# A change to a kernel

A Trainium2 kernel in raw Bass. Each change is traced through the code before it is run; then its result is given, and at the end why.

## The inputs

From the reference program:

~~~python
kernel_name = 'mk_flamingo_gated_d1_seqx_r8_8a0301'
~~~

The reference program's inputs, by name, type and shape:

~~~text
x: float32 [128, 64, 128]
ctx_1024: float32 [128, 64, 128]
g_xattn: float32 [1]
g_ffn: float32 [1]
L0_xattn_W_q: float32 [128, 128]
L0_xattn_b_q: float32 [128]
L0_xattn_W_k: float32 [128, 128]
L0_xattn_b_k: float32 [128]
L0_xattn_W_v: float32 [128, 128]
L0_xattn_b_v: float32 [128]
L0_xattn_W_o: float32 [128, 128]
L0_xattn_b_o: float32 [128]
L0_ffn_w_red: float32 [128, 16]
L0_ffn_wg: float32 [8, 16]
L0_ffn_W1: float32 [8, 128, 256]
L0_ffn_b1: float32 [8, 256]
L0_ffn_W2: float32 [8, 256, 128]
L0_ffn_b2: float32 [8, 128]
~~~

## The kernel

This version passes the check below. Parts that the changes do not touch are left out, as marked.

~~~python
from contextlib import ExitStack
import concourse.bass as bass
from concourse import mybir
ALU = mybir.AluOpType
ACT = mybir.ActivationFunctionType
F32 = mybir.dt.float32
BF16 = mybir.dt.bfloat16
U32 = mybir.dt.uint32
I32 = mybir.dt.int32
AX_X = mybir.AxisListType.X
P = 128
D = 128
H = 16
DK = D // H
S = 64
B = 128
N = B * S
UNIT = P
CU = 4
CT = CU * UNIT
NC_ = N // CT
NU = N // UNIT
# ... lines 23 to 26 left out
EPS = 1e-5
ISC = float(DK) ** -0.5
NE = 8
GD = 16
HID = 256
HH = HID // P
# ... lines 33 to 38 stand in the diff
    with es:
        def sb(name, shape, dt=F32):
            return es.enter_context(nc.sbuf_tensor(name, shape, dt))
        def pb(name, shape, dt=F32):
            return es.enter_context(nc.psum_tensor(name, shape, dt))
        def sem(name):
            return es.enter_context(nc.semaphore(name))
        x_t = x.rearrange("(t two) s d -> (two s) t d", two=2)
        c_t = ctx_in.rearrange("(t two) s d -> (two s) t d", two=2)
        out_rows = out.rearrange("b s d -> (b s) d")
        records = nc.dram_tensor("records", [NT * P, RW], F32, kind="Internal").ap()
        ident = sb("ident", [P, P])
        w16 = sb("w16", [P, 2, G, GH, HR])
        wv = sb("wv", [P, D])
        wo = sb("wo", [P, 2, CJ, D])
        b16 = sb("b16", [P, 2, G])
# ... lines 55 to 61 stand in the diff
        ksum = sb("ksum", [P, 32])
        mhalf = sb("mhalf", [P, CU])
        tri = sb("tri", [P, P], BF16)
# ... lines 65 to 72 stand in the diff
        wred = sb("wred", [P, GD])
        wredT = sb("wredT", [GD, P])
        wgs = sb("wgs", [NE, GD])
        wg2 = sb("wg2", [NE, GD])
        wgn = sb("wgn", [NE, GD])
# ... lines 78 to 84 stand in the diff
        XR = sb("XR", [P, NU, RW])
        X = XR[:, :, 0:D]
        XC = [sb(f"XC{i}", [P, CU, D]) for i in range(2)]
        C = [sb(f"C{i}", [P, CU, D]) for i in range(2)]
        st = sb("st", [P, CU, 6])
# ... lines 90 to 96 stand in the diff
        Q16 = [sb(f"Q16{i}", [P, G, CT]) for i in range(2)]
        qb = sb("qb", [P, G, CT], BF16)
        kT = [sb(f"kT{i}", [P, G, CT]) for i in range(2)]
        kb = sb("kb", [P, G, CT], BF16)
        Kd = [sb(f"Kd{i}", [P, G, GH, CT], BF16) for i in range(2)]
        Qd = [sb(f"Qd{i}", [P, G, GH, CT]) for i in range(2)]
        V = [sb(f"V{i}", [P, CU, H, 32]) for i in range(2)]
        mx = sb("mx", [P, CU, G, GH, HR])
# ... lines 105 to 116 stand in the diff
        w2 = kd0[:, NE * HID:2 * NE * HID].rearrange("p (e m c) -> p e m c", e=NE, m=HH)
        b2r = kd1[:, 0:NE * D].rearrange("p (e c) -> p e c", e=NE)
        qd0 = Qd[0][:, :, :, :].rearrange("p g h t -> p (g h t)")
        rr = [qd0[:, RW * i:RW * i + RW] for i in range(NB)]
        at = RW * NB
        fo = [qd0[:, at + D * i:at + D * i + D] for i in range(NB)]
        at += D * NB
        ft, fx, fxT = ([qd0[:, at + D * (2 * k + i):at + D * (2 * k + i) + D] for i in range(2)] for k in range(3))
        at += 6 * D
        w1s = [qd0[:, at + HID * i:at + HID * i + HID] for i in range(2)]
        at += 2 * HID
        fh = [qd0[:, at + HID * i:at + HID * i + HID].rearrange("p (m t) -> p m t", m=HH) for i in range(2)]
        cmpt = Qd[1][:, 0, 0:2, :].rearrange("p a b -> p (a b)")[:, 0:NT * NE].rearrange("p (t e) -> p t e", e=NE)
        oh = (Qd[1][:, 1, 0, :].bitcast(BF16))[:, 0:NU * NE].rearrange("p (u e) -> p u e", e=NE)
        s2p = [pb(f"s2p{i}", [P, 512]) for i in range(2)]
        s1p = [pb(f"s1p{i}", [P, 512]) for i in range(2)]
        pvp = pb("pvp", [P, 512])
        m0 = pb("m0", [P, 512])
        m1 = pb("m1", [P, 512])
        m2 = pb("m2", [P, 512])
        w_in = sem("w_in")
        memset_done = sem("memset_done")
        x_in = [sem(f"x_in{i}") for i in range(2)]
# ... lines 140 to 153 left out
        xb_ok = sem("xb_ok")
# ... lines 155 to 162 left out
        k_sb = sem("k_sb")
# ... lines 164 to 167 left out
        mx_ok = sem("mx_ok")
        mT_ps = sem("mT_ps")
        s2_ps = sem("s2_ps")
        pt_ok = sem("pt_ok")
        pv_ps = sem("pv_ps")
        rec_ok = sem("rec_ok")
        ot_ok = sem("ot_ok")
        o_ps = sem("o_ps")
        x1_ok = sem("x1_ok")
# ... lines 177 to 181 left out
        wgn_ok = sem("wgn_ok")
        wgT_ok = sem("wgT_ok")
        wc_ok = sem("wc_ok")
        chain = sem("chain")
        pchain = sem("pchain")
        gs1 = sem("gs1")
# ... lines 188 to 193 stand in the diff
        g_lg = sem("g_lg")
        g_lgv = sem("g_lgv")
        diff_ok = sem("diff_ok")
        ex_ok = sem("ex_ok")
        oh_ok = sem("oh_ok")
        cnt_ps = sem("cnt_ps")
# ... lines 200 to 207 left out
        f_w = sem("f_w")
        f_h = sem("f_h")
        f_g = sem("f_g")
        f_o = sem("f_o")
        f_t = sem("f_t")
        f_out = sem("f_out")
# ... lines 214 to 236 stand in the diff
            with eng.Fori(1, NT // NB, 1) as i:
                for q in range(NB):
                    step(NB * i + q, q, 2, True)
            for k in range(NT, NT + 2):
                step(k, k % NB, 3 if k > NT else 2, False)
        block = es.enter_context(nc.Block())
        @block.sync
        def _(sp):
            sp.wait_ge(memset_done, 1)
            sp.dma_start(wq[:, :], W_q).then_inc(w_in, 16)
            sp.dma_start(wk[:, :], W_k).then_inc(w_in, 16)
            sp.dma_start(wv[:, :], W_v).then_inc(w_in, 16)
            for i, b_ in enumerate((b_q, b_k)):
                sp.dma_start(brow[:, i, :, :, 0:DK], b_.rearrange("(o g h d) -> o g h d", o=1, g=G, h=GH)).then_inc(w_in, 16)
            for b in range(2):
                for j in range(CJ):
                    r = 32 * j + HR * b
                    sp.dma_start(wo[r:r + DK, b], W_o.rearrange("(j g d) n -> j d g n", j=CJ, g=4)[j]).then_inc(w_in, 16)
            sp.dma_start(bv[:, :], b_v.rearrange("(o n) -> o n", o=1).to_broadcast([P, D])).then_inc(w_in, 16)
            sp.dma_start(bo[:, :], b_o.rearrange("(o n) -> o n", o=1).to_broadcast([P, D])).then_inc(w_in, 16)
            sp.dma_start(gx[:, :], g_xattn.rearrange("(o n) -> o n", o=1).to_broadcast([P, 1])).then_inc(w_in, 16)
            sp.dma_start(gf[:, :], g_ffn.rearrange("(o n) -> o n", o=1).to_broadcast([P, 1])).then_inc(w_in, 16)
            sp.dma_start(wred[:, :], w_red).then_inc(w_in, 16)
            sp.dma_start(wgs[:, :], wg).then_inc(w_in, 16)
            sp.dma_start(b1s[:, :], b1.rearrange("e (m p) -> (e m) p", m=HH)).then_inc(w_in, 16)
# ... lines 262 to 273 stand in the diff
                        sp.wait_ge(memset_done, 2)
                    if not isinstance(s, int) or s >= 2:
                        sp.wait_ge(s1_ps, 2 * CU * (s - 1))
                    sp.wait_ge(kb_ok, 2 * s + 2)
                    for g in range(G):
# ... lines 279 to 284 stand in the diff
            for e in range(NE):
                sp.dma_start(w2[:, e], W2.rearrange("e (m p) c -> e p m c", m=HH)[e]).then_inc(we_in, 16)
            sp.dma_start(kd1[:, 0:NE * D],
                         b2.rearrange("(o e) c -> o (e c)", o=1).to_broadcast([P, NE * D])).then_inc(we_in, 16)
            sp.wait_ge(rec_out, 16 * NU)
            sp.wait_ge(g_lgv, NC_)
            def load(i, q):
                if not isinstance(i, int):
                    sp.wait_ge(scat[q], (i - q) * (16 // NB))
                sp.dma_start(rr[q], records[bass.ds(P * i, P), :]).then_inc(r_in[q], 16)
            for q in range(NB):
                load(q, q)
            with sp.Fori(1, NT // NB, 1) as k:
                for q in range(NB):
                    load(NB * k + q, q)
            for q in range(NB):
                sp.wait_ge(scat[q], 16 * (NT // NB))
        @block.gpsimd
        def _(pool):
            nc.gpsimd.memset(brow[:, :, :, :, :], 0.0).then_inc(pool_step, 1)
            nc.gpsimd.memset(one[:, :], 1.0)
            nc.gpsimd.memset(mhalf[:, :], -0.5)
# ... lines 307 to 309 left out
            nc.gpsimd.memset(ident[:, :], 0.0).then_inc(pool_step, 1)
            pool.wait_ge(pool_step, 2)
            nc.gpsimd.affine_select(out=ident[:, :], in_=ident[:, :], compare_op=ALU.not_equal, fill=1.0, base=0,
                                    pattern=[[-1, P]], channel_multiplier=1).then_inc(setup_p, 1)
            nc.gpsimd.memset(V[0][:, :, :, :], 0.0)
            nc.gpsimd.memset(V[1][:, :, :, :], 0.0).then_inc(setup_p, 1)
# ... lines 316 to 330 left out
            nc.gpsimd.iota(tile_i[:, :], pattern=[[1, NT]], base=0, channel_multiplier=0)
            nc.gpsimd.iota(token[:, :], pattern=[[P, NU]], base=0, channel_multiplier=1).then_inc(pchain, 1)
# ... lines 333 to 335 left out
            nc.gpsimd.tensor_copy(tile_no[:, :], tile_i[:, :])
            nc.gpsimd.tensor_copy(XR[:, :, R_ID].bitcast(I32), token[:, :])
            nc.gpsimd.memset(blank[:, R_ID:R_ID + 1].bitcast(I32), N).then_inc(pchain, 1)
            pool.wait_ge(pchain, 2)
            pool.dma_start(records.rearrange("(t p) w -> p t w", p=P),
                           blank[:, :].rearrange("p (o w) -> p o w", o=1).to_broadcast([P, NT, RW])).then_inc(fill_ok, 16)
            pool.wait_ge(nrm_ok, 1)
            nc.gpsimd.tensor_tensor(nrm[:, 1:2], nrm[:, 0:1], nrm[:, 3:4], ALU.pow).then_inc(nrm_ok, 1)
            pool.wait_ge(setup_a, 1)
            pool.wait_ge(w_in, 16 * NW)
            nc.gpsimd.tensor_scalar(tgbo[:, :], bo[:, :], tg[:, 0:1], None, ALU.mult).then_inc(pool_step, 1)
            pool.wait_ge(pool_step, 3)
            def norm(c, p):
                pool.wait_ge(stats, c + 1)
                nc.gpsimd.tensor_tensor(rstd[:, :], ve[:, :], mhalf[:, :], ALU.pow).then_inc(rstd_ok, 1)
                pool.wait_ge(rstd_ok, c + 1)
                if not isinstance(c, int) or c >= 1:
                    pool.wait_ge(xT_ps, c)
                settle(pool)
                for u in range(CU):
                    i = nc.gpsimd.tensor_scalar(xn[:, u, :], XC[p][:, u, :],
                                                mv[:, u, 0:1], rstd[:, u:u + 1], ALU.subtract, ALU.mult)
                i.then_inc(xn_ok, 1)
                for u in range(CU):
# ... lines 360 to 377 stand in the diff
            for u in range(NU):
                nc.gpsimd.indirect_dma_start(out=records, out_offset=bass.IndirectOffsetOnAxis(ap=pos[:, u:u + 1], axis=0),
                                             in_=XR[:, u, :], in_offset=None).then_inc(rec_out, 16)
            def scatter(i, q):
                pool.wait_ge(f_out, i + 1)
                settle(pool)
                nc.gpsimd.indirect_dma_start(
                    out=out_rows, out_offset=bass.IndirectOffsetOnAxis(ap=rr[q][:, R_ID:R_ID + 1].bitcast(U32), axis=0),
# ... lines 386 to 391 left out
        def _(act):
# ... lines 393 to 396 left out
            nc.scalar.activation(b16[:, 1, :], m0[:, G:2 * G], ACT.Copy).then_inc(setup_a, 1)
            act.wait_ge(setup_a, 3)
            nc.scalar.activation(tgf[:, :], gf[:, :], ACT.Tanh).then_inc(setup_a, 1)
            def exp(s, u):
                c = s - 2
                for g in range(G):
                    act.wait_ge(s2_ps, 2 * CU * c + 2 * u + g + 1)
                    if u < 2:
                        if not isinstance(s, int) or s >= 3:
                            act.wait_ge(pv_ps, CU * c + u - 1)
                    else:
# ... lines 408 to 416 stand in the diff
                if attend:
                    exp(s, 0)
                if proj:
                    if not isinstance(s, int) or s >= 1:
                        act.wait_ge(kd_in[1 - p], kd_count(s, p))
                    for g, m in enumerate((m0, m1)):
                        act.wait_ge(k_ps, 2 * s + g + 1)
                        nc.scalar.activation(kb[:, g, :], m[:, :], ACT.Identity, bias=b16[:, 1, g:g + 1]).then_inc(kb_ok, 1)
                if attend:
                    for u in range(1, CU):
                        exp(s, u)
                if proj:
                    for g, m in enumerate((m0, m1)):
                        nc.scalar.activation(kT[p][:, g, :], m[:, :], ACT.Identity, bias=b16[:, 1, g:g + 1]).then_inc(k_sb, 1)
                if peak:
                    if isinstance(s, int) and s == 1:
                        act.wait_ge(hm_ok, 3)
                    act.wait_ge(qm_ok, 2 * s)
                    for h in range(GH):
                        a = nc.scalar.activation(Qd[1 - p][:, 1, h, :], Q16[1 - p][:, 1, :], ACT.Copy, scale=hmask[:, h:h + 1])
                    a.then_inc(qd_a, 1)
                if proj:
                    for g, m in enumerate(s1p):
# ... lines 440 to 463 stand in the diff
                    i, p = k - 1, 1 - q % 2
                    e = act.value_load(eid[0:1, bass.ds(i, 1)], min_val=0, max_val=NE - 1)
                    act.wait_ge(f_h, i + 1)
                    if not isinstance(i, int) or i >= 2:
                        act.wait_ge(f_o, i - 1)
                    for m in range(HH):
                        a = nc.scalar.activation(fh[p][:, m, :], s1p[p][:, P * m:P * m + P], ACT.Gelu,
                                                 bias=b1c[:, bass.ds(e, 1), m])
# ... lines 472 to 474 left out
        def _(dve):
# ... lines 476 to 482 left out
            nc.vector.tensor_copy(w16[:, 0, :, :, 0:DK], wq[:, :].rearrange("p (g h d) -> p g h d", g=G, h=GH))
            nc.vector.tensor_copy(w16[:, 1, :, :, 0:DK], wk[:, :].rearrange("p (g h d) -> p g h d", g=G, h=GH)).then_inc(setup_v, 1)
            def stat(c, p):
                dve.wait_ge(x_in[p], 16 * (c // 2) + 16 if isinstance(c, int) else 8 * (c - p) + 16)
                if not isinstance(c, int) or c >= 1:
                    dve.wait_ge(xn_ok, c)
                for u in range(CU):
                    i = nc.vector.bn_stats(st[:, u, :], XC[p][:, u, :])
                i.then_inc(stat_step, 1)
                dve.wait_ge(stat_step, 2 * c + 1)
                settle(dve)
                for u in range(CU):
                    i = nc.vector.bn_aggr(mv[:, u, :], st[:, u, :])
                i.then_inc(stat_step, 1)
                dve.wait_ge(stat_step, 2 * c + 2)
                nc.vector.tensor_scalar_add(ve[:, :], mv[:, :, 1], EPS).then_inc(stats, 1)
            def peak_of(s, u):
                for g in range(G):
                    dve.wait_ge(s1_ps, 2 * CU * (s - 1) + 2 * u + g + 1)
                    if u == 0 and g == 0 and (not isinstance(s, int) or s >= 2):
                        dve.wait_ge(mT_ps, 2 * s - 2)
                    nc.vector.tensor_reduce(mx[:, u, g, :, DK], s1p[g][:, :].rearrange("p (h k) -> p h k", h=GH),
                                            AX_X, ALU.max).then_inc(mx_ok, 1)
            def norm_of(s, u):
                n = CU * (s - 2) + u
                dve.wait_ge(pv_ps, n + 1)
                nc.vector.reciprocal(rec[:, :], pvp[:, CJ * S:2 * CJ * S]).then_inc(rec_ok, 1)
                dve.wait_ge(rec_ok, n + 1)
                if u >= 2 or not isinstance(s, int) or s >= 3:
                    dve.wait_ge(o_ps, n - 1)
                nc.vector.tensor_tensor(OT[u % 2][:, :, :].rearrange("p g q -> p (g q)"), pvp[:, 0:CJ * S], rec[:, :],
                                        ALU.mult).then_inc(ot_ok, 1)
            def x1_of(s, u):
                n = CU * (s - 2) + u
                dve.wait_ge(o_ps, n + 1)
                dve.wait_ge(xb_ok, s - 1)
                xu = X[:, bass.ds(n, 1), :].rearrange("p o d -> p (o d)")
                nc.vector.scalar_tensor_tensor(out=xu, in0=m2[:, 0:D], scalar=tg[:, 0:1], in1=xu,
                                               op0=ALU.mult, op1=ALU.add).then_inc(x1_ok, 1)
            vc = [0]
            def link(i):
                vc[0] += 1
                i.then_inc(chain, 1)
                dve.wait_ge(chain, vc[0])
            nc.vector.memset(nrm[:, 3:4], 0.5)
            link(nc.vector.tensor_tensor(wg2[:, :], wgs[:, :], wgs[:, :], ALU.mult))
            nc.vector.tensor_reduce(nrm[:, 0:1], wg2[:, :], AX_X, ALU.add).then_inc(nrm_ok, 1)
            dve.wait_ge(nrm_ok, 2)
            link(nc.vector.tensor_scalar_max(nrm[:, 2:3], nrm[:, 1:2], 1e-4))
            link(nc.vector.reciprocal(nrm[:, 0:1], nrm[:, 2:3]))
# ... lines 533 to 549 stand in the diff
                    norm_of(s, 1)
                    x1_of(s, 0)
                if peak:
                    peak_of(s, 2)
                    peak_of(s, 3)
                if proj and (not isinstance(s, int) or s + 1 < NC_):
                    stat(s + 1, 1 - p)
                if attend:
                    norm_of(s, 2)
                    x1_of(s, 1)
                if peak:
                    for g, m in enumerate(s1p):
                        dve.wait_ge(mT_ps, 2 * (s - 1) + g + 1)
                        nc.vector.tensor_tensor(Q16[1 - p][:, g, :], Q16[1 - p][:, g, :], m[:, :],
                                                ALU.subtract).then_inc(qm_ok, 1)
                    dve.wait_ge(qm_ok, 2 * s - 1)
                    if isinstance(s, int) and s == 1:
                        dve.wait_ge(hm_ok, 3)
                    for h in range(GH):
                        i = nc.vector.tensor_scalar(Qd[1 - p][:, 0, h, :], Q16[1 - p][:, 0, :], hmask[:, h:h + 1], None, ALU.mult)
                    i.then_inc(qd_v, 1)
                if attend:
                    norm_of(s, 3)
                    x1_of(s, 2)
                if proj:
# ... lines 575 to 578 left out
                if attend:
                    x1_of(s, 3)
                if proj:
                    dve.wait_ge(v_ps, s + 1)
                    if isinstance(s, int) and s < 2:
                        dve.wait_ge(setup_p, 2)
                    for b in range(2):
                        r = slice(S * b, S * b + S)
                        i = nc.vector.tensor_tensor(
                            V[p][r, :, :, HR * b:HR * b + DK],
# ... lines 589 to 620 stand in the diff
            def wide(ap):
# ... lines 622 to 629 stand in the diff
            link(nc.vector.reciprocal(col(3), col(1)))
            link(nc.vector.tensor_tensor(col(4), col(2), col(3), ALU.mult))
            dve.wait_ge(setup_a, 4)
            nc.vector.tensor_scalar(XR[:, :, R_GATE], col(4), tgf[:, 0:1], None, ALU.mult).then_inc(gate_ok, 1)
            link(nc.vector.tensor_tensor(ky, ex, wide(col(2)), ALU.is_equal))
            link(nc.vector.tensor_tensor(ky, ky, per_expert(rank[:, :]), ALU.mult))
            link(nc.vector.tensor_reduce(col(5), ky, AX_X, ALU.max))
            nc.vector.tensor_tensor(oh[:, :, :], ky, wide(col(5)), ALU.is_equal).then_inc(oh_ok, 1)
            dve.wait_ge(cnt_ps, 2)
            nc.vector.tensor_copy(tot, m1[:, :].rearrange("p (u e) -> p u e", e=NE))
            link(nc.vector.tensor_copy(ta, m1[:, :].rearrange("p (u e) -> p u e", e=NE)))
            a, b, k = ta, tb, 1
            while k < NU:
                nc.vector.tensor_copy(b[:, 0:k, :], a[:, 0:k, :])
                link(nc.vector.tensor_tensor(b[:, k:NU, :], a[:, k:NU, :], a[:, 0:NU - k, :], ALU.add))
                a, b, k = b, a, 2 * k
            tl = lambda n: col(6 + n)[:, 0:NE]
            link(nc.vector.tensor_scalar_add(tl(0).bitcast(I32), a[:, NU - 1, :], float(P - 1)))
            link(nc.vector.tensor_single_scalar(tl(1).bitcast(I32), tl(0).bitcast(I32), 7, ALU.arith_shift_right))
            nc.vector.tensor_copy(tl(2), tl(1).bitcast(I32))
            link(nc.vector.tensor_copy(tl(3), tl(1).bitcast(I32)))
            c, d, k = 3, 4, 1
            while k < NE:
                nc.vector.tensor_copy(tl(d)[:, 0:k], tl(c)[:, 0:k])
                link(nc.vector.tensor_tensor(tl(d)[:, k:NE], tl(c)[:, k:NE], tl(c)[:, 0:NE - k], ALU.add))
                c, d, k = d, c, 2 * k
            link(nc.vector.tensor_tensor(tl(5), tl(c), tl(2), ALU.subtract))
            link(nc.vector.tensor_scalar_mul(tl(5), tl(5), float(P)))
            link(nc.vector.tensor_tensor(b, a, tot, ALU.subtract))
            link(nc.vector.tensor_tensor(b, b, per_expert(tl(5)), ALU.add))
            link(nc.vector.tensor_tensor(b, m0[:, :].rearrange("p (u e) -> p u e", e=NE), b, ALU.add))
            link(nc.vector.tensor_tensor(b, b, oh[:, :, :], ALU.mult))
            link(nc.vector.tensor_reduce(col(1), b, AX_X, ALU.add))
            nc.vector.tensor_copy(pos[:, :], col(1)).then_inc(pos_ok, 1)
            link(nc.vector.tensor_tensor(
# ... lines 665 to 668 left out
            nc.vector.tensor_scalar_min(eid[:, :], cnt, float(NE - 1)).then_inc(eid_ok, 1)
            dve.wait_ge(eid_ok, 1)
            dve.wait_ge(we_in, 16 * (2 + NE))
            def ft_norm(i, q):
# ... lines 673 to 679 left out
                nc.vector.tensor_scalar(fx[p], rr[q][:, 0:D], rr[q][:, R_MEAN:R_MEAN + 1], rr[q][:, R_RSTD:R_RSTD + 1],
                                        ALU.subtract, ALU.mult).then_inc(f_xn, 1)
            def ft_copy(i, q):
# ... lines 683 to 686 left out
                nc.vector.tensor_copy(fxT[p], s2p[p][:, 0:P]).then_inc(f_xT, 1)
            def stage(i, q):
# ... lines 689 to 692 left out
                nc.vector.tensor_copy(w1s[p], w1[:, bass.ds(e, 1), :].rearrange("p o h -> p (o h)")).then_inc(f_w, 1)
            def ft_out(i, q):
# ... lines 695 to 697 left out
                nc.vector.tensor_tensor(ft[p], (m0, m1)[p][:, 0:D], b2r[:, bass.ds(e, 1), :].rearrange("p o c -> p (o c)"),
                                        ALU.add).then_inc(f_t, 1)
# ... lines 700 to 702 left out
                nc.vector.scalar_tensor_tensor(out=fo[q], in0=ft[p], scalar=rr[q][:, R_GATE:R_GATE + 1],
                                               in1=rr[q][:, 0:D], op0=ALU.mult, op1=ALU.add).then_inc(f_out, 1)
# ... lines 705 to 725 left out
        def _(pe):
            pe.wait_ge(setup_p, 1)
            pe.wait_ge(w_in, 16 * NW)
            for g in range(2 * G):
                i = nc.tensor.matmul(m0[:, g:g + 1], brow[0:1, g // G, g % G].rearrange("p h r -> p (h r)"), one[0:1, 0:1],
                                     start=(g == 0), stop=True, skip_group_check=True)
            i.then_inc(setup_t, 1)
            nc.tensor.transpose(s1p[0][:, 0:NE * HH], b1s[:, :], ident[0:NE * HH, 0:NE * HH])
            nc.tensor.transpose(m1[0:GD, 0:P], wred[:, :], ident[:, :]).then_inc(setup_t, 1)
            pe.wait_ge(wgn_ok, 1)
            nc.tensor.transpose(m2[0:GD, 0:NE], wgn[:, :], ident[0:NE, 0:NE]).then_inc(setup_t, 1)
            pe.wait_ge(wgT_ok, 2)
            nc.tensor.matmul(pvp[:, 0:NE], wredT[:, :], wgT[:, :], start=True, stop=True).then_inc(setup_t, 1)
# ... lines 739 to 741 left out
            def scores2(s, u, p):
                for g in range(G):
                    n = 2 * CU * (s - 2) + 2 * u + g
                    if u or not isinstance(s, int) or s >= 3:
                        pe.wait_ge(pt_ok, n - 1)
                    if u == 0:
                        pe.wait_ge(qd_a if g else qd_v, s - 1)
                    for b in range(2):
                        t = slice(UNIT * u + S * b, UNIT * u + S * b + S)
                        i = nc.tensor.matmul(s2p[g][S * b:S * b + S, :].rearrange("p (h q) -> p h q", h=GH),
                                             kT[p][:, g, t], Qd[p][:, g, :, t], start=True, stop=True)
                    i.then_inc(s2_ps, 1)
            def scores1(s, u, p):
                for g in range(G):
                    n = 2 * CU * (s - 1) + 2 * u + g
                    if u or not isinstance(s, int) or s >= 2:
                        pe.wait_ge(mx_ok, n - 1)
                    for b in range(2):
                        t = slice(UNIT * u + S * b, UNIT * u + S * b + S)
                        i = nc.tensor.matmul(s1p[g][S * b:S * b + S, :].rearrange("p (h q) -> p h q", h=GH),
                                             qb[:, g, t], Kd[p][:, g, :, t], start=True, stop=True)
                    i.then_inc(s1_ps, 1)
            def values(s, u, p):
                n = CU * (s - 2) + u
                pe.wait_ge(pt_ok, 2 * n + 2)
                if u == 0:
                    pe.wait_ge(v_sb, s - 1)
                if u or not isinstance(s, int) or s >= 3:
                    pe.wait_ge(ot_ok, n)
                for j in range(CJ):
                    nc.tensor.matmul(pvp[32 * j:32 * j + 32, CJ * S:2 * CJ * S], ksum[:, :],
                                     PT[u % 2][:, 4 * j:4 * j + 4, :].rearrange("p h q -> p (h q)"),
                                     start=True, stop=False, skip_group_check=True)
                for g in range(4):
                    for j in range(CJ):
                        i = nc.tensor.matmul(pvp[32 * j:32 * j + 32, S * g:S * g + S], V[p][:, u, 4 * j + g, :],
                                             PT[u % 2][:, 4 * j + g, :], start=False, stop=(g == 3), skip_group_check=True)
                i.then_inc(pv_ps, 1)
            def project_out(s, u):
                n = CU * (s - 2) + u
                pe.wait_ge(ot_ok, n + 1)
                if u or not isinstance(s, int) or s > 2:
                    pe.wait_ge(x1_ok, n)
                for g in range(4):
                    for b in range(2):
# ... lines 787 to 793 stand in the diff
                        pe.wait_ge(v_sb, s)
                    for u in range(CU):
                        i = nc.tensor.transpose(m0[:, UNIT * u:UNIT * u + UNIT], xn[:, u, :], ident[:, :])
                    i.then_inc(xT_ps, 1)
                    pe.wait_ge(c_in[p], 16 * (s // 2) + 16 if isinstance(s, int) else 8 * (s - p) + 16)
                    for u in range(CU):
                        i = nc.tensor.transpose(m1[:, UNIT * u:UNIT * u + UNIT], C[p][:, u, :], ident[:, :])
                    i.then_inc(cT_ps, 1)
                if attend:
                    scores2(s, 0, p)
                if peak:
# ... lines 805 to 807 left out
                if proj:
                    pe.wait_ge(xT_sb, s + 1)
                    pe.wait_ge(cT_sb, s + 1)
                    for g, m in enumerate((m0, m1)):
                        nc.tensor.matmul(m[:, :], w16[:, 1, g].rearrange("p h r -> p (h r)"), cT[:, :], start=True,
                                         stop=True).then_inc(k_ps, 1)
                if attend:
                    scores2(s, 1, p)
                    values(s, 0, p)
                if peak:
                    scores1(s, 1, 1 - p)
                if attend:
# ... lines 820 to 822 left out
                if peak:
                    scores1(s, 2, 1 - p)
                if attend:
                    scores2(s, 3, p)
                if peak:
                    scores1(s, 3, 1 - p)
                if attend:
                    values(s, 2, p)
                    project_out(s, 1)
                if peak:
                    pe.wait_ge(mx_ok, 2 * CU * s)
                    for g, m in enumerate(s1p):
                        for u in range(CU):
                            i = nc.tensor.transpose(m[:, UNIT * u:UNIT * u + UNIT],
                                                    mx[:, u, g].rearrange("p h r -> p (h r)"), ident[:, :])
                        i.then_inc(mT_ps, 1)
                if attend:
                    values(s, 3, p)
                if proj:
                    for g, m in enumerate(s1p):
                        if peak:
# ... lines 844 to 849 stand in the diff
                    pe.wait_ge(k_sb, 2 * s + 2)
                    for u in range(CU):
                        i = nc.tensor.matmul(m0[:, D * u:D * u + D], cT[:, UNIT * u:UNIT * u + UNIT], wv[:, :],
                                             start=(u == 0), stop=(u == CU - 1), skip_group_check=True)
# ... lines 854 to 883 stand in the diff
            pe.wait_ge(eid_ok, 1)
            pe.wait_ge(we_in, 16 * (2 + NE))
            def tstep(k, q, head, tail):
                p = q % 2
                if tail:
                    pe.wait_ge(f_xn, k + 1)
                    if not isinstance(k, int) or k >= 2:
                        pe.wait_ge(f_xT, k - 1)
                    nc.tensor.transpose(s2p[p][:, 0:P], fx[p], ident[:, :]).then_inc(f_tr, 1)
                if head >= 1 and (tail or k == NT):
# ... lines 894 to 896 left out
                    if not isinstance(i, int) or i >= 2:
                        pe.wait_ge(f_g, i - 1)
                    for m in range(HH):
                        j = nc.tensor.matmul(s1p[r][:, P * m:P * m + P], w1s[r][:, P * m:P * m + P], fxT[r],
                                             start=(m == 0), stop=(m == HH - 1), skip_group_check=True)
                    j.then_inc(f_h, 1)
                if head >= 2:
                    i = k - 2
                    e = pe.value_load(eid[0:1, bass.ds(i, 1)], min_val=0, max_val=NE - 1)
                    pe.wait_ge(f_g, i + 1)
                    if not isinstance(i, int) or i >= 2:
                        pe.wait_ge(f_t, i - 1)
                    for m in range(HH):
                        j = nc.tensor.matmul((m0, m1)[p][:, 0:D], fh[p][:, m, :],
                                             w2[:, bass.ds(e, 1), m, :].rearrange("p o c -> p (o c)"),
                                             start=(m == 0), stop=(m == HH - 1))
# ... lines 913 to 932 left out
~~~

## The check

Each version is built for the chip and then run in the instruction-level simulator with its race detector on. The run must end, and the outputs must be finite and agree with the reference within bounds. A version can fail by a data race, a semaphore race, a deadlock, NaN or inf, wrong values, a read of memory that it has not written, or a refusal by the build. The simulator fills memory that was never written with NaN and refuses most reads of bytes that still belong to an earlier tile.

## Change 1, to the kernel above

~~~diff
--- before.py
+++ after.py
@@ -33,6 +33,7 @@
 NT = N // P + NE
 RW = D + 4
 R_RSTD, R_MEAN, R_GATE, R_ID = D, D + 1, D + 2, D + 3
+GL = 2 * D
 NB = 8
 def gated_block(nc, x, ctx_in, g_xattn, g_ffn, W_q, b_q, W_k, b_k, W_v, b_v, W_o, b_o, w_red, wg, W1, b1, W2, b2, out):
     es = ExitStack()
@@ -55,7 +56,6 @@
         hmask = sb("hmask", [P, GH])
         one = sb("one", [1, 1])
         bv = sb("bv", [P, D])
-        bo = sb("bo", [P, D])
         tgbo = sb("tgbo", [P, D])
         gx = sb("gx", [P, 1])
         tg = sb("tg", [P, 1])
@@ -65,8 +65,6 @@
         ones = sb("ones", [P, P], BF16)
         rank = sb("rank", [P, NE])
         tile_no = sb("tile_no", [P, NT])
-        tile_i = sb("tile_i", [P, NT], I32)
-        token = sb("token", [P, NU], I32)
         blank = sb("blank", [P, RW])
         tgf = sb("tgf", [P, 1])
         gf = sb("gf", [P, 1])
@@ -78,7 +76,6 @@
         wgT = sb("wgT", [GD, NE])
         nrm = sb("nrm", [NE, 4])
         wc = sb("wc", [P, NE])
-        b1s = sb("b1s", [NE * HH, P])
         b1c = sb("b1c", [P, NE, HH])
         eid = sb("eid", [P, NT], I32)
         pos = sb("pos", [P, NU], U32)
@@ -90,7 +87,12 @@
         mv = sb("mv", [P, CU, 2])
         ve = sb("ve", [P, CU])
         rstd = sb("rstd", [P, CU])
-        shift = sb("shift", [P, CU])
+        gst = sb("gst", [P, CU, 6])
+        gmv = sb("gmv", [P, CU, 2])
+        gve = sb("gve", [P, CU])
+        grstd = sb("grstd", [P, CU])
+        wmean = sb("wmean", [GD, 2])
+        lg = sb("lg", [P, NU, NE])
         xn = sb("xn", [P, CU, D])
         xT = sb("xT", [P, CT])
         cT = sb("cT", [P, CT])
@@ -105,12 +107,13 @@
         PT = [sb(f"PT{i}", [P, H, S]) for i in range(2)]
         rec = sb("rec", [P, CJ * S])
         OT = [sb(f"OT{i}", [P, CJ, S]) for i in range(2)]
-        lg, ex, ky, ta = (V[0][:, i].rearrange("p h r -> p (h r)").rearrange("p (u e) -> p u e", e=NE) for i in range(CU))
+        ex, ky, ta, _ = (V[0][:, i].rearrange("p h r -> p (h r)").rearrange("p (u e) -> p u e", e=NE) for i in range(CU))
         tb, pf, tot, cmpb = (V[1][:, i].rearrange("p h r -> p (h r)").rearrange("p (u e) -> p u e", e=NE) for i in range(CU))
-        wq, wk = (PT[0][:, 2 * i:2 * i + 2, :].rearrange("p h q -> p (h q)") for i in range(2))
+        wq, wk, bo, b1s = (PT[0][:, 2 * i:2 * i + 2, :].rearrange("p h q -> p (h q)") for i in range(4))
+        b1s = b1s[0:NE * HH, :]
+        tile_i, token = eid, pos[:, :].bitcast(I32)
         brow = PT[1][0:1, 0:2 * P // 32, :].rearrange("p h q -> p (h q)").rearrange("p (i g h r) -> p i g h r", i=2, g=G, h=GH)
         small = PT[0][:, :, :].rearrange("p h q -> p (h q)")
-        gT = [xT, cT]
         kd0 = Kd[0][:, :, :, :].rearrange("p g h t -> p (g h t)").bitcast(F32)
         kd1 = Kd[1][:, :, :, :].rearrange("p g h t -> p (g h t)").bitcast(F32)
         w1 = kd0[:, 0:NE * HID].rearrange("p (e h) -> p e h", e=NE)
@@ -188,6 +191,7 @@
         g_stat = sem("g_stat")
         g_rstd = sem("g_rstd")
         g_xn = sem("g_xn")
+        g_cp = sem("g_cp")
         g_pay = sem("g_pay")
         g_tr = sem("g_tr")
         g_xT = sem("g_xT")
@@ -214,23 +218,19 @@
         scat = [sem(f"scat{i}") for i in range(NB)]
         NW = 5 + 2 * CJ + 3 + 4
         def steps(eng, step):
+            def at(s):
+                step(s, s % 2, s < NC_, 1 <= s <= NC_, 2 <= s <= NC_ + 1, s >= 3)
             for s in range(4):
-                step(s, s % 2, s < NC_, s >= 1, s >= 2)
+                at(s)
             with eng.Fori(2, NC_ // 2 - 1, 1) as i:
                 for p in range(2):
-                    step(2 * i + p, p, True, True, True)
-            for s in range(NC_ - 2, NC_ + 2):
-                step(s, s % 2, s < NC_, s < NC_ + 1, True)
+                    step(2 * i + p, p, True, True, True, True)
+            for s in range(NC_ - 2, NC_ + 3):
+                at(s)
         def settle(eng):
             eng.sem_inc(passed, 1)
         def kd_count(s, p):
             return 256 * ((s + 1) // 2) if isinstance(s, int) else 128 * (s + p)
-        def pairs(eng, step):
-            for p in range(2):
-                step(p, p)
-            with eng.Fori(1, NC_ // 2, 1) as i:
-                for p in range(2):
-                    step(2 * i + p, p)
         def tiles(eng, step):
             for k in range(NB):
                 step(k, k, min(k, 2), True)
@@ -262,12 +262,10 @@
             for c in range(2):
                 sp.dma_start(XC[c][:, :, :], x_t[:, CU * c:CU * c + CU]).then_inc(x_in[c], 16)
                 sp.dma_start(C[c][:, :, :], c_t[:, CU * c:CU * c + CU]).then_inc(c_in[c], 16)
-            def step(s, p, proj, peak, attend):
+            def step(s, p, proj, peak, attend, gate):
                 if not isinstance(s, int) or s + 2 < NC_:
                     sp.wait_ge(cT_ps, s + 1)
                     cu = bass.ds(CU * (s + 2), CU)
-                    sp.wait_ge(xb_ok, s + 1)
-                    sp.dma_start(XC[p][:, :, :], x_t[:, cu]).then_inc(x_in[p], 16)
                     sp.dma_start(C[p][:, :, :], c_t[:, cu]).then_inc(c_in[p], 16)
                 if proj:
                     if isinstance(s, int) and s == 0:
@@ -279,6 +277,11 @@
                         for h in range(GH):
                             r = slice(HR * h, HR * h + DK)
                             sp.dma_start(Kd[p][r, g, h, :], kb[r, g, :]).then_inc(kd_in[p], 16)
+                if not isinstance(s, int) or s + 2 < NC_:
+                    sp.wait_ge(xb_ok, s + 1)
+                    if gate:
+                        sp.wait_ge(g_tr, s - 2)
+                    sp.dma_start(XC[p][:, :, :], x_t[:, cu]).then_inc(x_in[p], 16)
             steps(sp, step)
             sp.wait_ge(s1_ps, 2 * NU)
             sp.dma_start(w1[:, :, :], W1.rearrange("e c h -> c e h")).then_inc(we_in, 16)
@@ -360,18 +363,23 @@
                     i = nc.gpsimd.tensor_tensor(X[:, bass.ds(CU * c + u, 1), :].rearrange("p o d -> p (o d)"),
                                                 XC[p][:, u, :], tgbo[:, :], ALU.add)
                 i.then_inc(xb_ok, 1)
-            pairs(pool, norm)
-            def gate_norm(c, p):
+            norm(0, 0)
+            def gate_norm(c):
                 pool.wait_ge(g_stat, c + 1)
-                nc.gpsimd.tensor_tensor(rstd[:, :], ve[:, :], mhalf[:, :], ALU.pow).then_inc(g_rstd, 1)
+                nc.gpsimd.tensor_tensor(grstd[:, :], gve[:, :], mhalf[:, :], ALU.pow).then_inc(g_rstd, 1)
                 pool.wait_ge(g_rstd, c + 1)
-                nc.gpsimd.tensor_tensor(shift[:, :], mv[:, :, 0], rstd[:, :], ALU.mult)
-                nc.gpsimd.tensor_copy(XR[:, bass.ds(CU * c, CU), R_MEAN], mv[:, :, 0])
-                nc.gpsimd.tensor_copy(XR[:, bass.ds(CU * c, CU), R_RSTD], rstd[:, :]).then_inc(g_pay, 1)
-                pool.wait_ge(g_pay, 2 * c + 1)
                 settle(pool)
-                nc.gpsimd.tensor_scalar(shift[:, :], shift[:, :], -1.0, None, ALU.mult).then_inc(g_pay, 1)
-            pairs(pool, gate_norm)
+                nc.gpsimd.tensor_copy(XR[:, bass.ds(CU * c, CU), R_MEAN], gmv[:, :, 0])
+                nc.gpsimd.tensor_copy(XR[:, bass.ds(CU * c, CU), R_RSTD], grstd[:, :]).then_inc(g_pay, 1)
+            def step(s, p, proj, peak, attend, gate):
+                if gate:
+                    pool.wait_ge(x1_ok, CU * (s - 2))
+                    settle(pool)
+                    nc.gpsimd.tensor_copy(XC[p][:, :, :], X[:, bass.ds(CU * (s - 3), CU), :]).then_inc(g_cp, 1)
+                    gate_norm(s - 3)
+                if proj and (not isinstance(s, int) or s + 1 < NC_):
+                    norm(s + 1, 1 - p)
+            steps(pool, step)
             pool.wait_ge(fill_ok, 16)
             pool.wait_ge(pos_ok, 1)
             pool.wait_ge(gate_ok, 1)
@@ -408,9 +416,11 @@
                         act.wait_ge(pv_ps, CU * c + u - 1)
                     nc.scalar.activation(PT[u % 2][:, GH * g:GH * g + GH, :], s2p[g][:, :].rearrange("p (h q) -> p h q", h=GH),
                                          ACT.Exp).then_inc(pt_ok, 1)
-            def step(s, p, proj, peak, attend):
+            def step(s, p, proj, peak, attend, gate):
                 if proj:
                     act.wait_ge(xT_ps, s + 1)
+                    if not isinstance(s, int) or s >= 4:
+                        act.wait_ge(g_lg, s - 3)
                     nc.scalar.activation(xT[:, :], m0[:, :], ACT.Copy).then_inc(xT_sb, 1)
                     act.wait_ge(cT_ps, s + 1)
                     nc.scalar.activation(cT[:, :], m1[:, :], ACT.Copy).then_inc(cT_sb, 1)
@@ -440,24 +450,12 @@
                         act.wait_ge(q_ps, 2 * s + g + 1)
                         nc.scalar.activation(Q16[p][:, g, :], m[:, :], ACT.Identity, bias=b16[:, 0, g:g + 1],
                                              scale=ISC).then_inc(q_sb, 1)
+                if gate:
+                    act.wait_ge(g_tr, s - 2)
+                    nc.scalar.activation(xT[:, :], m1[:, :], ACT.Copy).then_inc(g_xT, 1)
             steps(act, step)
-            def gate_xn(c, p):
-                act.wait_ge(g_pay, 2 * c + 2)
-                if not isinstance(c, int) or c >= 1:
-                    act.wait_ge(g_tr, c)
-                for u in range(CU):
-                    i = nc.scalar.activation(xn[:, u, :], X[:, bass.ds(CU * c + u, 1), :].rearrange("p o d -> p (o d)"),
-                                             ACT.Identity, bias=shift[:, u:u + 1], scale=rstd[:, u:u + 1])
-                i.then_inc(g_xn, 1)
-            def gate_copy(c, p):
-                gate_xn(c, p)
-                act.wait_ge(g_tr, c + 1)
-                if not isinstance(c, int) or c >= 2:
-                    act.wait_ge(g_lg, c - 1)
-                nc.scalar.activation(gT[p][:, :], s2p[p][:, :], ACT.Copy).then_inc(g_xT, 1)
-            pairs(act, gate_copy)
             act.wait_ge(diff_ok, 1)
-            nc.scalar.activation(ex, lg, ACT.Exp).then_inc(ex_ok, 1)
+            nc.scalar.activation(ex, lg[:, :, :], ACT.Exp).then_inc(ex_ok, 1)
             act.wait_ge(eid_ok, 1)
             def tstep(k, q, head, tail):
                 if head >= 1 and (tail or k == NT):
@@ -533,17 +531,42 @@
             nc.vector.tensor_scalar(wgn[:, :], wgs[:, :], nrm[:, 0:1], None, ALU.mult).then_inc(wgn_ok, 1)
             dve.wait_ge(setup_t, 2)
             nc.vector.tensor_copy(b1c[:, :, :].rearrange("p e m -> p (e m)"), s1p[0][:, 0:NE * HH])
-            nc.vector.tensor_copy(wredT[:, :], m1[0:GD, 0:P]).then_inc(wgT_ok, 1)
+            link(nc.vector.tensor_copy(wredT[:, :], m1[0:GD, 0:P]))
+            link(nc.vector.tensor_reduce(wmean[:, 0:1], wredT[:, :], AX_X, ALU.add))
+            link(nc.vector.tensor_scalar_mul(wmean[:, 1:2], wmean[:, 0:1], 1.0 / D))
+            nc.vector.tensor_scalar(wredT[:, :], wredT[:, :], wmean[:, 1:2], None, ALU.subtract).then_inc(wgT_ok, 1)
             dve.wait_ge(setup_t, 3)
             nc.vector.tensor_copy(wgT[:, :], m2[0:GD, 0:NE]).then_inc(wgT_ok, 1)
             dve.wait_ge(setup_t, 4)
             nc.vector.tensor_copy(wc[:, :], pvp[:, 0:NE]).then_inc(wc_ok, 1)
+            def gate_stat(c):
+                dve.wait_ge(x1_ok, CU * c + CU)
+                if not isinstance(c, int) or c >= 1:
+                    dve.wait_ge(g_pay, c)
+                for u in range(CU):
+                    i = nc.vector.bn_stats(gst[:, u, :], X[:, bass.ds(CU * c + u, 1), :].rearrange("p o d -> p (o d)"))
+                i.then_inc(gs1, 1)
+                dve.wait_ge(gs1, 2 * c + 1)
+                settle(dve)
+                for u in range(CU):
+                    i = nc.vector.bn_aggr(gmv[:, u, :], gst[:, u, :])
+                i.then_inc(gs1, 1)
+                dve.wait_ge(gs1, 2 * c + 2)
+                nc.vector.tensor_scalar_add(gve[:, :], gmv[:, :, 1], EPS).then_inc(g_stat, 1)
+            def gate_keep(c):
+                dve.wait_ge(g_lg, c + 1)
+                dve.wait_ge(g_pay, c + 1)
+                cu = bass.ds(CU * c, CU)
+                nc.vector.tensor_tensor(lg[:, cu, :], m2[:, GL:GL + CU * NE].rearrange("p (u e) -> p u e", e=NE),
+                                        XR[:, cu, R_RSTD:R_RSTD + 1].to_broadcast([P, CU, NE]), ALU.mult).then_inc(g_lgv, 1)
             stat(0, 0)
-            def step(s, p, proj, peak, attend):
+            def step(s, p, proj, peak, attend, gate):
                 if peak:
                     peak_of(s, 0)
                 if attend:
                     norm_of(s, 0)
+                if gate:
+                    gate_stat(s - 3)
                 if peak:
                     peak_of(s, 1)
                 if attend:
@@ -589,32 +612,9 @@
                             m0[r, :].rearrange("p (u h d) -> p u h d", u=CU, h=H),
                             bv[r, :].rearrange("p (o h d) -> p o h d", o=1, h=H).to_broadcast([S, CU, H, DK]), ALU.add)
                     i.then_inc(v_sb, 1)
+                if gate:
+                    gate_keep(s - 3)
             steps(dve, step)
-            def gate_stat(c, p):
-                if not isinstance(c, int) or c >= 1:
-                    dve.wait_ge(g_xn, c)
-                else:
-                    dve.wait_ge(x1_ok, NU)
-                for u in range(CU):
-                    i = nc.vector.bn_stats(st[:, u, :], X[:, bass.ds(CU * c + u, 1), :].rearrange("p o d -> p (o d)"))
-                i.then_inc(gs1, 1)
-                dve.wait_ge(gs1, 2 * c + 1)
-                settle(dve)
-                for u in range(CU):
-                    i = nc.vector.bn_aggr(mv[:, u, :], st[:, u, :])
-                i.then_inc(gs1, 1)
-                dve.wait_ge(gs1, 2 * c + 2)
-                nc.vector.tensor_scalar_add(ve[:, :], mv[:, :, 1], EPS).then_inc(g_stat, 1)
-            def gate_keep(c, p):
-                dve.wait_ge(g_lg, c + 1)
-                nc.vector.tensor_copy(lg[:, bass.ds(CU * c, CU), :],
-                                      s1p[p][:, 0:CU * NE].rearrange("p (u e) -> p u e", e=NE)).then_inc(g_lgv, 1)
-            def gate(c, p):
-                gate_stat(c, p)
-                if not isinstance(c, int) or c >= 1:
-                    gate_keep(c - 1, 1 - p)
-            pairs(dve, gate)
-            gate_keep(NC_ - 1, 1)
             dve.wait_ge(g_lgv, NC_)
             def col(a, n=1):
                 return small[:, a * NU:a * NU + n * NU]
@@ -622,8 +622,8 @@
                 return ap.rearrange("p (u o) -> p u o", o=1).to_broadcast([P, NU, NE])
             def per_expert(ap):
                 return ap.rearrange("p (o e) -> p o e", o=1).to_broadcast([P, NU, NE])
-            link(nc.vector.tensor_reduce(col(0), lg, AX_X, ALU.max))
-            nc.vector.tensor_tensor(lg, lg, wide(col(0)), ALU.subtract).then_inc(diff_ok, 1)
+            link(nc.vector.tensor_reduce(col(0), lg[:, :, :], AX_X, ALU.max))
+            nc.vector.tensor_tensor(lg[:, :, :], lg[:, :, :], wide(col(0)), ALU.subtract).then_inc(diff_ok, 1)
             dve.wait_ge(ex_ok, 1)
             nc.vector.tensor_reduce(col(1), ex, AX_X, ALU.add)
             link(nc.vector.tensor_reduce(col(2), ex, AX_X, ALU.max))
@@ -787,7 +787,7 @@
                         i = nc.tensor.matmul(m2[S * b:S * b + S, 0:D], OT[u % 2][:, g, :], wo[:, b, g, :],
                                              start=(g == 0), stop=(g == 3), skip_group_check=True)
                 i.then_inc(o_ps, 1)
-            def step(s, p, proj, peak, attend):
+            def step(s, p, proj, peak, attend, gate):
                 if proj:
                     pe.wait_ge(xn_ok, s + 1)
                     if not isinstance(s, int) or s >= 1:
@@ -844,6 +844,13 @@
                             pe.wait_ge(qm_ok, 2 * (s - 1) + g + 1)
                         nc.tensor.matmul(m[:, :], w16[:, 0, g].rearrange("p h r -> p (h r)"), xT[:, :], start=True,
                                          stop=True).then_inc(q_ps, 1)
+                if gate:
+                    if proj:
+                        pe.wait_ge(k_sb, 2 * s + 2)
+                    pe.wait_ge(g_cp, s - 2)
+                    for u in range(CU):
+                        i = nc.tensor.transpose(m1[:, UNIT * u:UNIT * u + UNIT], XC[p][:, u, :], ident[:, :])
+                    i.then_inc(g_tr, 1)
                 if attend:
                     project_out(s, 2)
                 if proj:
@@ -854,30 +861,15 @@
                     i.then_inc(v_ps, 1)
                 if attend:
                     project_out(s, 3)
+                if gate:
+                    pe.wait_ge(g_xT, s - 2)
+                    if not isinstance(s, int) or s >= 4:
+                        pe.wait_ge(g_lgv, s - 3)
+                    for u in range(CU):
+                        i = nc.tensor.matmul(m2[:, GL + NE * u:GL + NE * u + NE], xT[:, UNIT * u:UNIT * u + UNIT], wc[:, :],
+                                             start=True, stop=True, skip_group_check=True)
+                    i.then_inc(g_lg, 1)
             steps(pe, step)
-            def gate_logits(c, p):
-                pe.wait_ge(g_xT, c + 1)
-                if isinstance(c, int) and c < 2:
-                    pe.wait_ge(mx_ok, 2 * NU)
-                else:
-                    pe.wait_ge(g_lgv, c - 1)
-                for u in range(CU):
-                    i = nc.tensor.matmul(s1p[p][:, NE * u:NE * u + NE], gT[p][:, UNIT * u:UNIT * u + UNIT], wc[:, :],
-                                         start=(u == 0), stop=(u == CU - 1), skip_group_check=True)
-                i.then_inc(g_lg, 1)
-            def gate_tr(c, p):
-                pe.wait_ge(g_xn, c + 1)
-                if isinstance(c, int) and c < 2:
-                    pe.wait_ge(pt_ok, 2 * NU)
-                else:
-                    pe.wait_ge(g_xT, c - 1)
-                for u in range(CU):
-                    i = nc.tensor.transpose(s2p[p][:, UNIT * u:UNIT * u + UNIT], xn[:, u, :], ident[:, :])
-                i.then_inc(g_tr, 1)
-                if not isinstance(c, int) or c >= 1:
-                    gate_logits(c - 1, 1 - p)
-            pairs(pe, gate_tr)
-            gate_logits(NC_ - 1, 1)
             pe.wait_ge(oh_ok, 1)
             nc.tensor.matmul(m0[:, :], tri[:, :], oh[:, :, :].rearrange("p u e -> p (u e)"), start=True, stop=True).then_inc(cnt_ps, 1)
             nc.tensor.matmul(m1[:, :], ones[:, :], oh[:, :, :].rearrange("p u e -> p (u e)"), start=True, stop=True).then_inc(cnt_ps, 1)
~~~

### Trace

1. Hunks in order.
- Constants: `GL = 2 * D` = 256, a column offset in PSUM bank `m2`.
- Buffers: `bo`, `b1s`, `tile_i`, `token` and `shift` lose their own storage. `gst`, `gmv`, `gve`, `grstd`, `wmean` and `lg` are added.
- Aliases: `wq, wk, bo, b1s` lie in `PT[0]`, `tile_i` in `eid`, `token` in `pos`, and `ex, ky, ta` in `V[0]`.
- Semaphore `g_cp` is added; `steps` gains a `gate` flag and runs to s = NC_+2; `pairs` is removed.
- SP: the `XC[p]` reload moves behind the Kd DMAs and waits on `g_tr`.
- Pool: `norm` and `gate_norm` are moved into the steps; a gate copy into `XC[p]` is added.
- ACT: a `g_lg` wait before `xT`, and a gate copy `m1` to `xT`.
- DVE: `wredT` is centred, and `gate_stat` and `gate_keep` run in the steps.
- PE: gate transposes into `m1`, and logits into `m2[:, 256:288]`.

2. Trips. N = 8192, NC_ = 16, NU = 64. `steps` gives s = 0..3, then `Fori(2, 7)` with s = 4..13, then 14..18. Gate runs for s = 3..18, so c = s-3 covers 0..15. `peak` covers 1..16 and `attend` 2..17, so s = 18 does only the gate.

3. Aliases. `PT[0]` has 16x64 columns. Slices 0:2, 2:4, 4:6 and 6:8 are disjoint, 128 columns each, which equals D and P. The first overwrite is `exp(2, 0)`. It follows Q16 data that derive from `xn_ok`, which Pool raises after `tgbo` has read `bo`. PE transposes `b1s` in setup, before its first step, and `exp` waits for a later PE increment. `eid` and `pos` are [P, 72] and [P, 64] of 4-byte types, matching the iotas. Pool copies both into `tile_no` and `XR` early, and DVE rewrites them only after the steps. The widths and lifetimes fit.

4. Space. Removed: 512+512+288+256+16 bytes. Added: 96+32+16+16+8+2048. Net growth is about 0.6 KiB; the total cannot be formed because declarations are left out.

5. Is the algebra intact? The old path normalised x, then multiplied by `wc`. The new one takes (x . (w - mean_d w)) * rstd, and x . (w - mean w) equals (x - mean) . w. `wredT` is [GD, 128], its free axis is d, and `1.0 / D` is the matching divisor. The three RAW links use `link`. The last operation raises `wgT_ok`, and PE waits for 2 of it. `gate_keep` multiplies by `XR[..., R_RSTD]` after `g_pay >= c+1`. The values agree.

6. `XC[p]` at s = 3: Pool waits `x1_ok >= 4`, meaning chunk 0 is complete, then overwrites `XC[1]`. `norm(3)` in step 2 has read it and waited `stats >= 4`, so DVE's reads have ended. PE transposes after `g_cp >= 1`. SP reloads chunk 5 after `xb_ok >= 4` and `g_tr >= 1`. At s = 13, chunk 15 is loaded after `g_tr >= 11`.

7. Is the tail unprotected, since s = 14 has no reload? At s = 16 Pool rewrites `XC[0]` and waits only `x1_ok >= 56`. Those DVE increments need `o_ps >= 56` from PE at s = 15, later in PE program order than the transposes of s = 14. The Trainium skill, page "TensorE: Matmul & The Clock Gate", has MATMULs starting and ending in program order, so the reads are finished. s = 17 and 18 follow the same chain with 60 and 64.

8. `xT` and `m1`. In a projecting step, `k_sb >= 2s+2` protects `m1` from the transposes. ACT waits `g_tr >= s-2`, later on PE than the Q matmuls reading `xT`. PE's logits wait `g_xT >= s-2`, which also releases `m1` for the next step. ACT at s = 4 waits `g_lg >= 1` before rewriting `xT`. At s = 16..18 there is no such wait, but `g_tr` comes from PE work issued after the previous logits, closing that WAR.

9. Statistics. `gate_stat(c)` waits `g_pay >= c` before rewriting `gst` and `gmv`; Pool raises it after its read of `gmv`. `gs1` separates `bn_stats`, `bn_aggr` and the add. Pool writes `grstd` and waits `g_rstd` before copying. The operands are SBUF and `gate_keep` takes only one tensor from PSUM.

10. Can it deadlock? At a middle step s = 8, Pool needs `x1_ok >= 24` from step 7, then `g_stat >= 6` from DVE early in step 8. PE's transposes need `g_cp >= 6`. ACT's copy needs `g_tr >= 6`. The logits need `g_xT >= 6` and `g_lgv >= 5` from step 7. DVE `stat(9)` needs chunk 9, loaded by SP in step 7 behind `g_tr >= 5`. No later-step dependency appears. At s = 18 the counts reach `g_tr` 16, `g_lgv` 16 and `g_pay` 16, which satisfies `dve.wait_ge(g_lgv, NC_)`.

11. Later reuse. `ex` overwrites `V[0]` after `diff_ok`, which follows all `pv_ps` waits on DVE. The `m0` and `m1` counting matmuls follow `oh_ok`. The removed `mx_ok` and `pt_ok` waits belonged to `s1p` and `s2p`, which the gate no longer uses.

12. Bank `m2` is now shared: `project_out` writes columns 0:128 and the gate columns 256:288, on all partitions. At s = 3, `project_out(3, 3)` has n = 7 and raises `o_ps` to 8. DVE then runs `x1_of(3, 3)`: `dve.wait_ge(o_ps, n + 1)` and reads `m2[:, 0:D]`. The next PE instructions are the logits, waiting `g_xT >= 1` and, from s = 4, `g_lgv >= s-3`. Is either behind that read? `g_xT` comes from ACT after `g_tr`, raised before `project_out(s, 2)`. `g_lgv >= s-3` comes from `gate_keep` one step earlier. Neither implies `x1_ok >= 4*(s-1)`. The logits can therefore write `m2` exactly while DVE reads it.

13. Different columns do not help. The Trainium skill, page "PSUM — Partial Sum Buffer", says a TensorE write and a VectorE read of one bank and quadrant at once raise `PSUM_COLLISION`, disjoint columns included. Here both cover all four quadrants. The bytes are disjoint, and `start=True` clears bits rather than data, so the values themselves would stay right if only bytes were compared.

14. The reverse direction: `gate_keep` reads `m2`, then `project_out(s+1, 0)` writes it after `ot_ok`, which DVE raises in `norm_of(s+1, 0)`, behind `gate_keep` in its strict FIFO. That side is ordered.

15. Ranking. Deadlock, stale buffers and values close on the counts above. The one open pair is the gate logits on PE against `x1_of(s, 3)` on DVE in bank `m2`, recurring for s = 3..17, with both released close to the same moment. The forecast is a bank conflict first at s = 3; the remaining doubt is whether the check treats disjoint columns of one bank as a conflict.

Verdict before the run: it fails with a data race (chance of passing: 40 in 100).

### Result

The version failed with a data race.

~~~text
RaceCondition: Single-core race (core 0)
WRITE(XC1) without proper synchronization with prior op READ(XC1) which is Pool instruction #73, but this WRITE is only synchronized with Pool instructions through #68.
Prior Instruction I-504 :  PL TensorTensor out=[dt.float32@XR_set+1584:[[8448, 128], [1, 128]]] in=[dt.float32@XC1_set:[[512, 128], [1, 128]], dt.float32@tgbo_set:[[128, 128], [1, 128]]] op=AluOpType.add 
Current Instruction I-510 :  PL TensorCopy out=[dt.float32@XC1_set:[[512, 128], [1, 512]]] in=[dt.float32@XR_set:[[8448, 128], [132, 4], [1, 128]]]  update:S[g_cp]++1
~~~

## Trying a fix

`XR_set+1584` is 12 rows of 132, so I-504 is the `u=0` add of `norm(3)`. I-510 is the added `tensor_copy` into `XC[1]` at s = 3. Step 6 of the trace considered only DVE's reads of that buffer. `x1_ok >= 4` comes from chunk 0 and proves nothing about `norm(3)`, issued in step 2; Pool order alone does not prove its reads complete. `xb_ok` reaches `s + 1` on the last add of `norm(s)`, the count SP awaits before reloading. Pool needs that wait for every projecting step; at s = 16 to 18 step 7's chain applies. Waiting at the copy lets the other Pool work stand. Separately, step 12's unordered `m2` pair is real by the PSUM page: the logits need `x1_ok >= CU * (s - 1)` while `attend` holds.

~~~diff
--- before.py
+++ after.py
@@ -375,4 +375,6 @@
                 if gate:
                     pool.wait_ge(x1_ok, CU * (s - 2))
+                    if proj:
+                        pool.wait_ge(xb_ok, s + 1)
                     settle(pool)
                     nc.gpsimd.tensor_copy(XC[p][:, :, :], X[:, bass.ds(CU * (s - 3), CU), :]).then_inc(g_cp, 1)
@@ -864,4 +866,6 @@
                 if gate:
                     pe.wait_ge(g_xT, s - 2)
+                    if attend:
+                        pe.wait_ge(x1_ok, CU * (s - 1))
                     if not isinstance(s, int) or s >= 4:
                         pe.wait_ge(g_lgv, s - 3)
~~~

At s = 3 Pool waits for `xb_ok` 4, already issued by `norm(3)`; at s = 15 it waits for 16, the final value. The next increment follows the wait. PE's count 4(s - 1) is reached by `x1_of(s, 3)`, which needs only the earlier `project_out(s, 3)`, so neither wait closes a cycle. No storage is added. The remaining risk is a hidden fault in the aliases or the new gate buffers, some of whose uses lie in left-out lines. Chance of passing: 82 in 100.

The patched version passed the check.

The run confirms that the two waits together pass the check; it was not made on a chip. The `xb_ok` hunk cures the reported fault. The `m2` hunk was not tested alone, so the check's need for it is unproven. PE gives up starting the logits beside `x1_of(s, 3)`. "Considered only DVE's reads" is false: step 6 also says "`norm(3)` in step 2 has read it". "Needs only" omits `dve.wait_ge(xb_ok, s - 1)`. A wait at the end of `norm` would also serve.

## Why change 1 failed

The message supplies the rule: a Pool write after a Pool read of the same bytes needs a wait or an explicit drain that covers the read. Before the change Pool only read `XC`; SP alone wrote it, each reload behind its own `xb_ok` wait.

A chip would likely be unharmed by this pair. Both operands cover 128 partitions from the same start, and the GPSIMD page has each core begin the next instruction after its share of the last. The same core therefore reads and then writes. The wait only satisfies the check for this pair.

The trace in hindsight. The class was reached by a wrong cause: the trace blamed bank `m2`, while the message names XC1. Step 6 decided the miss. Its "`norm(3)` in step 2 has read it" is false under the checker, which had no proof that the read was complete. Step 15's "The one open pair" is false, since the XC1 pair was open too.

The `m2` pair of step 12 was never reported. In the failing version no printed line orders the logits after `x1_of(3, 3)`, and the PSUM page calls that overlap a collision. The patched version orders them by `x1_ok`, so its pass does not settle whether the checker objects to disjoint columns.

To carry over. When a change makes Pool write a buffer that Pool itself read earlier, find the wait or explicit drain that covers that last read: for a wait, Pool waits for the increment of the read or of a later Pool compute instruction, as here on the last add, or for another engine's increment that itself follows such an increment. A wait for an increment that does not depend on the read, such as one for an older chunk, does not cover it.
